# Softmax denominators of the last attention layer: direct accumulation for the last two key tiles of each row block, later issue of the pair-summed matmuls, and a small shift in the vector engine's schedule

A Trainium2 kernel in raw Bass, reviewed for correctness before it was run.

## The reference

~~~python
import numpy as np
import jax
import jax.numpy as jnp
def _softmax(x, axis=-1):
    return jax.nn.softmax(x, axis=axis)
def _gelu(x):
    return jax.nn.gelu(x, approximate=True)
def _silu(x):
    return jax.nn.silu(x)
def _sigmoid(x):
    return jax.nn.sigmoid(x)
def _layernorm(x, axis=-1, eps=1e-05):
    m = jnp.mean(x, axis=axis, keepdims=True)
    v = jnp.var(x, axis=axis, keepdims=True)
    return (x - m) / jnp.sqrt(v + eps)
def _scatter_add(tgt, idx, src, axis=0):
    return tgt.at[idx].add(src)
def _segment_sum(src, seg, n):
    return jax.ops.segment_sum(src, seg, n)
kernel_name = 'mk_gnn_resnorm_d4_gnn_r8_66909f'
def setup_inputs(seed: int=0):
    np.random.seed(seed)
    _w = jnp.asarray
    def _rec_inputs():
        import jax
        import jax.numpy as jnp
        _gk = jax.random.key(seed)
        x = -0.0002117 + 1 * jax.random.normal(jax.random.fold_in(_gk, 1), (1250, 512), jnp.float32)
        src = jax.random.randint(jax.random.fold_in(_gk, 2), (20000,), 0, 1250, jnp.int32)
        dst = jax.random.randint(jax.random.fold_in(_gk, 3), (20000,), 0, 1250, jnp.int32)
        _o = jnp.argsort(dst, stable=True)
        src = src[_o]
        dst = dst[_o]
        edge_attr_8 = 0.0012443 + 1.0001 * jax.random.normal(jax.random.fold_in(_gk, 11), (20000, 8), jnp.float32)
        edge_type_2 = jax.random.randint(jax.random.fold_in(_gk, 13), (20000,), 0, 2, jnp.int32)
        edge_weight = jax.random.uniform(jax.random.fold_in(_gk, 14), (20000,), jnp.float32, 0.0, 0.999999)
        return (x, src, dst, edge_attr_8, edge_type_2, edge_weight)
    x, src, dst, edge_attr_8, edge_type_2, edge_weight = _rec_inputs()
    def _L0_gnn_setup():
        import jax, jax.numpy as jnp
        import numpy as np
        N_NODES = 6250
        N_EDGES = 200000
        IN_F = 512
        OUT_F = 512
        key = jax.random.key(seed)
        k1, k2, k3, k4, k5 = jax.random.split(key, 5)
        input = jax.random.normal(k1, (N_NODES, IN_F), dtype=jnp.float32)
        edge_index = jax.random.randint(k2, (2, N_EDGES), 0, N_NODES, dtype=jnp.int64)
        edge_vals = jax.random.uniform(k3, (N_EDGES,), dtype=jnp.float32)
        stdv = 1.0 / np.sqrt(OUT_F)
        weight = jax.random.uniform(k4, (IN_F, OUT_F), dtype=jnp.float32, minval=-stdv, maxval=stdv)
        bias = jax.random.uniform(k5, (OUT_F,), dtype=jnp.float32, minval=-stdv, maxval=stdv)
        return {'input': input, 'edge_index': edge_index, 'edge_vals': edge_vals, 'weight': weight, 'bias': bias}
    _L0_gnn_all = _L0_gnn_setup()
    _L0_gnn_in = {k: v for k, v in _L0_gnn_all.items() if k in ('weight', 'bias')}
    del _L0_gnn_all
    def _L1_gnn_setup():
        import jax, jax.numpy as jnp
        import numpy as np
        NUM_RELATIONS = 2
        NUM_BASES = 30
        HIDDEN = 512
        N_NODES = 1250
        N_EDGES = 20000
        def rgcn_gate_layer(x, row, col, edge_type, basis, att, gate_w, root, bias):
            H = x.shape[1]
            w = jnp.einsum('rb,bio->rio', att, basis)
            x_j = x[col]
            msgs = []
            for r in range(NUM_RELATIONS):
                gate = jax.nn.sigmoid(x_j @ gate_w[r, :, 0])
                msgs.append(gate[:, None] * x_j @ w[r])
            msg = jnp.where((edge_type == 0)[:, None], msgs[0], msgs[1])
            agg = jax.ops.segment_sum(msg, row, num_segments=x.shape[0])
            return agg + x @ root + bias
        key = jax.random.key(seed)
        ks = jax.random.split(key, 16)
        H, R, B = (HIDDEN, NUM_RELATIONS, NUM_BASES)
        bound = 1.0 / np.sqrt(B * H)
        u = lambda k, shape: jax.random.uniform(k, shape, jnp.float32, -bound, bound)
        inp = {'x': jax.random.normal(ks[0], (N_NODES, H), jnp.float32), 'edge_index': jax.random.randint(ks[1], (2, N_EDGES), 0, N_NODES, jnp.int32), 'edge_type': jax.random.randint(ks[2], (N_EDGES,), 0, R, jnp.int32), 'basis1': u(ks[3], (B, H, H)), 'att1': u(ks[4], (R, B)), 'gate_w1': u(ks[5], (R, H, 1)), 'root1': u(ks[6], (H, H)), 'bias1': u(ks[7], (H,)), 'basis2': u(ks[8], (B, H, H)), 'att2': u(ks[9], (R, B)), 'gate_w2': u(ks[10], (R, H, 1)), 'root2': u(ks[11], (H, H)), 'bias2': u(ks[12], (H,))}
        return inp
    _L1_gnn_all = _L1_gnn_setup()
    _L1_gnn_in = {k: v for k, v in _L1_gnn_all.items() if k in ('basis1', 'att1', 'gate_w1', 'root1', 'bias1', 'basis2', 'att2', 'gate_w2', 'root2', 'bias2')}
    del _L1_gnn_all
    def _L2_gnn_setup():
        import jax, jax.numpy as jnp
        import numpy as np
        NUM_NODES = 6250
        NUM_EDGES = 200000
        IN_C = 512
        OUT_C = 512
        key = jax.random.key(seed)
        k1, k2, k3, k4 = jax.random.split(key, 4)
        x = jax.random.normal(k1, (NUM_NODES, IN_C), dtype=jnp.float32)
        edge_index = jax.random.randint(k2, (2, NUM_EDGES), 0, NUM_NODES, dtype=jnp.int64)
        lim = 1.0 / np.sqrt(IN_C)
        W = jax.random.uniform(k3, (OUT_C, IN_C), dtype=jnp.float32, minval=-lim, maxval=lim)
        b = jax.random.uniform(k4, (OUT_C,), dtype=jnp.float32, minval=-lim, maxval=lim)
        return {'x': x, 'edge_index': edge_index, 'W': W, 'b': b}
    _L2_gnn_all = _L2_gnn_setup()
    _L2_gnn_in = {k: v for k, v in _L2_gnn_all.items() if k in ('W', 'b')}
    del _L2_gnn_all
    def _L3_gnn_setup():
        import jax, jax.numpy as jnp
        import numpy as np
        N = 2500
        E = 40000
        D = 512
        H = 8
        DK = D // H
        key = jax.random.key(seed)
        ks = jax.random.split(key, 12)
        x = jax.random.normal(ks[0], (N, D), jnp.float32)
        rows = jnp.sort(jax.random.randint(ks[1], (E,), 0, N))
        cols = jax.random.randint(ks[2], (E,), 0, N)
        edge_index = jnp.stack([rows, cols]).astype(jnp.int32)
        att_bias = jax.random.normal(ks[3], (E, H), jnp.float32)
        s = float(1.0 / np.sqrt(D))
        Wq = jax.random.normal(ks[4], (D, D), jnp.float32) * s
        Wk = jax.random.normal(ks[5], (D, D), jnp.float32) * s
        Wv = jax.random.normal(ks[6], (D, D), jnp.float32) * s
        Wo = jax.random.normal(ks[7], (D, D), jnp.float32) * s
        bq = jnp.zeros((D,), jnp.float32)
        bk = jnp.zeros((D,), jnp.float32)
        bv = jnp.zeros((D,), jnp.float32)
        bo = jnp.zeros((D,), jnp.float32)
        return dict(x=x, edge_index=edge_index, att_bias=att_bias, Wq=Wq, bq=bq, Wk=Wk, bk=bk, Wv=Wv, bv=bv, Wo=Wo, bo=bo)
    _L3_gnn_all = _L3_gnn_setup()
    _L3_gnn_in = {k: v for k, v in _L3_gnn_all.items() if k in ('Wq', 'bq', 'Wk', 'bk', 'Wv', 'bv', 'Wo', 'bo')}
    del _L3_gnn_all
    return {'x': x, 'src': src, 'dst': dst, 'edge_attr_8': edge_attr_8, 'edge_type_2': edge_type_2, 'edge_weight': edge_weight, 'L0_gnn_weight': _L0_gnn_in['weight'], 'L0_gnn_bias': _L0_gnn_in['bias'], 'L1_gnn_basis1': _L1_gnn_in['basis1'], 'L1_gnn_att1': _L1_gnn_in['att1'], 'L1_gnn_gate_w1': _L1_gnn_in['gate_w1'], 'L1_gnn_root1': _L1_gnn_in['root1'], 'L1_gnn_bias1': _L1_gnn_in['bias1'], 'L1_gnn_basis2': _L1_gnn_in['basis2'], 'L1_gnn_att2': _L1_gnn_in['att2'], 'L1_gnn_gate_w2': _L1_gnn_in['gate_w2'], 'L1_gnn_root2': _L1_gnn_in['root2'], 'L1_gnn_bias2': _L1_gnn_in['bias2'], 'L2_gnn_W': _L2_gnn_in['W'], 'L2_gnn_b': _L2_gnn_in['b'], 'L3_gnn_Wq': _L3_gnn_in['Wq'], 'L3_gnn_bq': _L3_gnn_in['bq'], 'L3_gnn_Wk': _L3_gnn_in['Wk'], 'L3_gnn_bk': _L3_gnn_in['bk'], 'L3_gnn_Wv': _L3_gnn_in['Wv'], 'L3_gnn_bv': _L3_gnn_in['bv'], 'L3_gnn_Wo': _L3_gnn_in['Wo'], 'L3_gnn_bo': _L3_gnn_in['bo']}
def reference(x, src, dst, edge_attr_8, edge_type_2, edge_weight, L0_gnn_weight, L0_gnn_bias, L1_gnn_basis1, L1_gnn_att1, L1_gnn_gate_w1, L1_gnn_root1, L1_gnn_bias1, L1_gnn_basis2, L1_gnn_att2, L1_gnn_gate_w2, L1_gnn_root2, L1_gnn_bias2, L2_gnn_W, L2_gnn_b, L3_gnn_Wq, L3_gnn_bq, L3_gnn_Wk, L3_gnn_bk, L3_gnn_Wv, L3_gnn_bv, L3_gnn_Wo, L3_gnn_bo):
    import jax
    import jax.numpy as jnp
    def _L0_gnn_ref(input, edge_index, edge_vals, weight, bias):
        import jax, jax.numpy as jnp
        import numpy as np
        N_NODES = 6250
        N_EDGES = 200000
        IN_F = 512
        OUT_F = 512
        support = jnp.matmul(input, weight)
        dst, src = (edge_index[0], edge_index[1])
        messages = support[src] * edge_vals[:, None]
        output = jax.ops.segment_sum(messages, dst, num_segments=input.shape[0])
        return output + bias
    def _L1_gnn_ref(x, edge_index, edge_type, basis1, att1, gate_w1, root1, bias1, basis2, att2, gate_w2, root2, bias2):
        import jax, jax.numpy as jnp
        import numpy as np
        NUM_RELATIONS = 2
        NUM_BASES = 30
        HIDDEN = 512
        N_NODES = 1250
        N_EDGES = 20000
        def rgcn_gate_layer(x, row, col, edge_type, basis, att, gate_w, root, bias):
            H = x.shape[1]
            w = jnp.einsum('rb,bio->rio', att, basis)
            x_j = x[col]
            msgs = []
            for r in range(NUM_RELATIONS):
                gate = jax.nn.sigmoid(x_j @ gate_w[r, :, 0])
                msgs.append(gate[:, None] * x_j @ w[r])
            msg = jnp.where((edge_type == 0)[:, None], msgs[0], msgs[1])
            agg = jax.ops.segment_sum(msg, row, num_segments=x.shape[0])
            return agg + x @ root + bias
        row, col = (edge_index[0], edge_index[1])
        h = jax.nn.relu(rgcn_gate_layer(x, row, col, edge_type, basis1, att1, gate_w1, root1, bias1))
        out = rgcn_gate_layer(h, row, col, edge_type, basis2, att2, gate_w2, root2, bias2)
        return out
    def _L2_gnn_ref(x, edge_index, W, b):
        import jax, jax.numpy as jnp
        import numpy as np
        NUM_NODES = 6250
        NUM_EDGES = 200000
        IN_C = 512
        OUT_C = 512
        num_nodes = x.shape[0]
        src = edge_index[0]
        tar = edge_index[1]
        feat = jnp.einsum('ni,oi->no', x, W) + b
        ones_e = jnp.ones((src.shape[0],), dtype=feat.dtype)
        deg = jax.ops.segment_sum(ones_e, src, num_segments=num_nodes) + 1.0
        deg_inv_sqrt = jnp.where(deg > 0, deg ** (-0.5), 0.0)
        w = deg_inv_sqrt[src] * deg_inv_sqrt[tar]
        msgs = w[:, None] * feat[tar]
        out = jax.ops.segment_sum(msgs, src, num_segments=num_nodes)
        out = out + feat * (1.0 / deg)[:, None]
        return out
    def _L3_gnn_ref(x, edge_index, att_bias, Wq, bq, Wk, bk, Wv, bv, Wo, bo):
        import jax, jax.numpy as jnp
        import numpy as np
        N = 2500
        E = 40000
        D = 512
        H = 8
        DK = D // H
        n = x.shape[0]
        rows, cols = (edge_index[0], edge_index[1])
        q = (x @ Wq + bq).reshape(n, H, DK)
        k = (x @ Wk + bk).reshape(n, H, DK)
        v = (x @ Wv + bv).reshape(n, H, DK)
        scale = 1.0 / jnp.sqrt(jnp.asarray(DK, x.dtype))
        logits = jnp.einsum('ehd,ehd->eh', q[rows] * scale, k[cols]) + att_bias
        row_max = jax.ops.segment_max(logits, rows, num_segments=n)
        p = jnp.exp(logits - row_max[rows])
        denom = jax.ops.segment_sum(p, rows, num_segments=n)
        att = p / denom[rows]
        y = jax.ops.segment_sum(att[:, :, None] * v[cols], rows, num_segments=n)
        out = y.reshape(n, H * DK) @ Wo + bo
        return out
    edge_index = jnp.stack([src, dst])
    x = _layernorm(x + _L0_gnn_ref(x, edge_index, edge_weight, L0_gnn_weight, L0_gnn_bias), axis=-1)
    x = _layernorm(x + _L1_gnn_ref(x, edge_index, edge_type_2, L1_gnn_basis1, L1_gnn_att1, L1_gnn_gate_w1, L1_gnn_root1, L1_gnn_bias1, L1_gnn_basis2, L1_gnn_att2, L1_gnn_gate_w2, L1_gnn_root2, L1_gnn_bias2), axis=-1)
    x = _layernorm(x + _L2_gnn_ref(x, edge_index, L2_gnn_W, L2_gnn_b), axis=-1)
    x = _layernorm(x + _L3_gnn_ref(x, edge_index, edge_attr_8, L3_gnn_Wq, L3_gnn_bq, L3_gnn_Wk, L3_gnn_bk, L3_gnn_Wv, L3_gnn_bv, L3_gnn_Wo, L3_gnn_bo), axis=-1)
    return x
_drawn_inputs = setup_inputs
def setup_inputs(seed=0):
    import zlib
    import numpy as np
    out = dict(_drawn_inputs(seed))
    spreads = {'L3_gnn_bq': (0.0, 0.281),
     'L3_gnn_bk': (0.0, 0.8),
     'L3_gnn_bv': (0.0, 0.1),
     'L3_gnn_bo': (0.0, 0.1)}
    factors = {'L1_gnn_basis1': 8.0,
     'L1_gnn_att1': 8.0,
     'L1_gnn_gate_w1': 8.0,
     'L1_gnn_root1': 8.0,
     'L1_gnn_bias1': 8.0,
     'L1_gnn_basis2': 8.0,
     'L1_gnn_att2': 8.0,
     'L1_gnn_gate_w2': 8.0,
     'L1_gnn_root2': 5.854,
     'L1_gnn_bias2': 8.0}
    for name, (base, spread) in spreads.items():
        noise = np.random.default_rng([zlib.crc32(name.encode()), seed]).standard_normal(out[name].shape)
        drawn = base * np.exp(spread * noise) if base else spread * noise
        out[name] = jnp.asarray(drawn.astype(out[name].dtype))
    for name, factor in factors.items():
        out[name] = (out[name] * factor).astype(out[name].dtype)
    return out
~~~

## The kernel before

This version passed the check below.

Parts that the change does not touch are left out, as marked.

~~~python
from contextlib import ExitStack
import concourse.bass as bass
from concourse import mybir
F32 = mybir.dt.float32
F16 = mybir.dt.float16
BF16 = mybir.dt.bfloat16
I32 = mybir.dt.int32
ALU = mybir.AluOpType
ACT = mybir.ActivationFunctionType
AX = mybir.AxisListType
P = 128
NODES = 1250
NT = -(-NODES // P)
NN = NT * P
D = 512
FT = D // P
EDGES = 20000
EC = 125
CH = EDGES // EC
HALF = CH // 2
HEADS = 8
DK = D // HEADS
BASES = 30
BJ = BASES * FT
RELS = 2
EPS = 1e-5
CW = 32
TT = NN // CW
MA = 4
MH = CW * MA
PIECES = [(0, 512), (512, 1024), (1024, NN)]
HOTS = 8
FIXED = 4
MORE = 2
BIG = 1e30
QUADS = 2
RB = 256
NRB = NN // RB
STEPS = QUADS * NRB * NT
MSCALE = 64.0
LAST = NODES - (NT - 1) * P
REAL = [(0, 512), (512, 1024), (1024, NODES)]
MIXES = P // 4
BC = 8
GC = 2
BATCHES = CH // BC
BSCALE = 32768.0
DUMP = NN * NN
BIASES = ["b0", "bias1", "bias2", "b2", "bv", "bo"]
ZF = 40
ZS = 1
ZE = 3
ZB = 24
ZK = 8
M0 = 8
def gnn_resnorm(nc, a, out):
    ctx = ExitStack()
    with ctx:
        def sb(name, shape, dt):
            return ctx.enter_context(nc.sbuf_tensor(name, shape, dt))
        def sem(name):
            return ctx.enter_context(nc.semaphore(name))
        def dram(name, shape, dt):
            return nc.dram_tensor(name, shape, dt, kind="Internal").ap()
# ... lines 65 to 69 left out
        XX = sb("XX", [P, NT * D + FT * NN], F32)
        X = XX[:, 0:NT * D].rearrange("p (k f) -> p k f", k=NT)
        XT = XX[:, NT * D:].rearrange("p (f n) -> p f n", f=FT)
# ... lines 73 to 75 left out
        W = sb("W", [P, 3, FT, D], F32)
# ... lines 77 to 91 left out
        CT = R1[:, :].rearrange("p (r k n) -> p r k n", r=2, k=NT)
# ... lines 93 to 149 left out
        SUPS = [[w_b[:, k * D // 2:(k + 1) * D // 2].bitcast(F16) for k in range(NT)],
# ... lines 151 to 155 left out
        XTP = r3[:, 0:NT * D].rearrange("p (k f n) -> p k f n", k=NT, f=FT)
# ... lines 157 to 162 left out
        brow = r2[:, o:o + 2 * D].rearrange("p (a n) -> p a n", a=2)
        assert o + 2 * D <= NT * NN - 16 * D
        XT16 = XX[:, NT * D:].bitcast(F16).rearrange("p (q f n) -> p q f n", q=2, f=FT)
        W16 = w_b.bitcast(F16).rearrange("p (s q f n) -> p s q f n", s=3, q=2, f=FT)
        SUP = r3[:, 0:NT * D].bitcast(F16).rearrange("p (q k f) -> p q k f", q=2, k=NT)
        Z = r3.bitcast(F16).rearrange("p (r q k f) -> p r q k f", r=RELS, q=2, k=NT)
# ... lines 169 to 172 left out
        BASIS_FIRST = [four(r2, NT * NN - (4 - n) * 4 * D) for n in range(4)]
# ... lines 174 to 183 left out
        SPLITS = [(whole(0), 2), (whole(2 * FT * D), 2), (whole(3 * FT * D), 0), (whole(4 * FT * D), 1),
                  (whole(0), 2), (whole(FT * D), 0)]
        o = 5 * FT * D
        HT = r2[:, o:o + D]
# ... lines 188 to 191 left out
        BM = r2[:, 0:GC * BC * EC // 2].bitcast(F16).rearrange("p (c e) -> p c e", c=BC)
        BMW = r2[:, GC * BC * EC // 2:GC * BC * EC].bitcast(F16).rearrange("p (c e) -> p c e", c=BC)
        BK = r2[:, FT * D:FT * D + 2 * BC * EC].rearrange("p (s n) -> p s n", s=2)
        o = FT * D
        def tmp2(n):
            nonlocal o
            o += n
            assert o <= 2 * FT * D
            return r2[:, o - n:o]
        bsrc_c = tmp2(2 * EC).bitcast(I32).rearrange("p (g e) -> p g e", g=2)
# ... lines 202 to 207 left out
        KEPT = 2 * HEADS * NN // 2 + NN // 2 + RB
        o = KEPT
        def kept(n):
            nonlocal o
            o += n
            assert o <= NT * NN
            return r2[:, o - n:o]
        attr = kept(CH * HEADS).rearrange("p (c h) -> p c h", h=HEADS)
# ... lines 216 to 236 left out
        QHH = halves(r2, 0, P)
        QL = halves(r2, 1, DK + 1)
        KHD = halves(r2, 1, P)[DK:P]
        KHL = halves(r3, 0, P)
        KH = halves(r3, 1, DK + 1)
        half = NT * NN // 2
        VA = r1f[:, 0:NT * D].rearrange("p (k h e) -> p k h e", k=NT, h=HEADS)
# ... lines 244 to 252 left out
        o1 += NT
        rden = r1f[:, o1:o1 + QUADS * RB].rearrange("p (q r) -> p q r", q=QUADS)
        assert o1 + QUADS * RB <= half
        nmask = r1f[:, half:2 * half].bitcast(BF16).rearrange("p (i n) -> p i n", i=NT)
        o2 = HEADS * NN
        junk = r2[:, o2:o2 + NN // 2].bitcast(F16)
        negative = r2[0:DK, o2 + NN // 2 + P:o2 + NN // 2 + P + DK // 2].bitcast(F16)
        yT = XX[:, NT * D:NT * D + FT * RB].rearrange("p (f n) -> p f n", f=FT)
        o3 = NT * D + FT * RB
        y16 = XX[:, o3:o3 + FT * RB].bitcast(F16).rearrange("p (q f n) -> p q f n", q=2, f=FT)
        o3 += FT * RB
        def pair_major(region):
            return region.rearrange("p (g r u) -> p g r u", g=2, u=2)
        BW = 4 * RB
        BR = [w_b[:, 0:2 * BW], w_b[:, 2 * BW:4 * BW], XX[:, o3:o3 + 2 * BW]]
        NB = len(BR)
        o3 += 2 * BW
        SR = [pair_major(r) for r in (XX[:, o3:o3 + BW], r2[:, KEPT:KEPT + BW])]
        assert o3 + BW <= NT * D + FT * NN and KEPT + BW <= NT * NN
        Wo16 = r1f[:, half:half + FT * D].bitcast(F16).rearrange("p (q f n) -> p q f n", q=2, f=FT)
        o4 = half + FT * D
        ER = [pair_major(r1f[:, o4 + s * BW:o4 + (s + 1) * BW]) for s in range(4)]
        assert FT * D + 4 * BW <= half
        Wo = W[:, 2, :, :]
        PS = ctx.enter_context(nc.psum_tensor("PS", [P, 8, 512], F32))
# ... lines 278 to 373 left out
        v_made = sem("v_made")
        mt_done = sem("mt_done")
        nmask_made = sem("nmask_made")
        s_done = sem("s_done")
        s_used = sem("s_used")
        mxk_made = sem("mxk_made")
        mxt_done = sem("mxt_done")
        mx_made = sem("mx_made")
        mx_out = [sem(f"mx_out{q}") for q in range(QUADS)]
        mrow_in = [sem(f"mrow_in{q}") for q in range(QUADS)]
        kone_made = sem("kone_made")
        wo_in = sem("wo_in")
        bias_rd = [sem(f"bias_rd{i}") for i in range(NB)]
        st_done = sem("st_done")
        e_made = sem("e_made")
        p_made = sem("p_made")
        sum_made = sem("sum_made")
        pv_done = sem("pv_done")
        den_read = sem("den_read")
        den_first_read = sem("den_first_read")
        rden_made = sem("rden_made")
        y_read = sem("y_read")
        y_made = sem("y_made")
        yh_made = sem("yh_made")
        yl_made = sem("yl_made")
        woh_made = sem("woh_made")
        wol_made = sem("wol_made")
        p_done = sem("p_done")
        r_made = sem("r_made")
        stats_made = sem("stats_made")
        std4_made = sem("std4_made")
        shift_made = sem("shift_made")
        rows_made = sem("rows_made")
        out_sem = sem("out_sem")
        block = ctx.enter_context(nc.Block())
        def within(v, least, most):
            return nc.s_assert_within(v, least, most,
# ... lines 411 to 426 left out
        THREE = [(0, 0), (1, 0), (0, 1)]
        ZRELS = {1: RELS, 2: RELS, 3: 1}
        Z0 = {1: 0, 2: RELS * NT, 3: 2 * RELS * NT}
        NORMS = {0: 0, 2: 1, 3: 2}
        ZBATCH = 8
# ... lines 432 to 449 left out
        def lessened(o_, t):
            return [6 * (o_ + 1) + n for n, at in enumerate((4, 7, 9, 12, 15, 17)) if at == t and o_ < FT - 1]
        turns = [("q", g) for g in range(6)] + [("v", 0)]
        turns += [w for o_ in range(FT) for t in range(2 * NT) for w in finished(o_, t)] + [("m", 1)]
        turn_bank = [4, 5, 6, 7, 4, 5] + [6 + s % 2 for s in range(6, len(turns))]
        def BANK_OF(kind, g):
            return turn_bank[turns.index((kind, g))]
        def TURNED(i):
            return PS[:, 2 * (i % 2):2 * (i % 2) + 2, :].rearrange("p a b -> p (a b)").bitcast(F16)
        def mixes_of(i):
            ends = (M0, M0 + 1, M0 + 4, M0 + 7, M0 + 10, M0 + 13, M0 + 16, M0 + 20, MIXES, MIXES, MIXES)
            return range(ends[i], ends[i + 1])
        def SUM_BANK(s, i):
            return 6 if (s, i) == (0, 0) else 4 + i % 2
        def GATHERED(b):
            return 0 if b < NT else 2
        def MIXED(m):
            return 2 if m % 2 == 0 else 5 if m < M0 else 0 if m < MIXES else 1
        def bias_at(n):
            return b16[32 * (n % 4):32 * (n % 4) + 2, n // 4, :], ones16[32 * (n % 4):32 * (n % 4) + 2, :]
        ORDER = [(t, q) for q in range(QUADS) for t in range(2)]
        ORDER += [(t, q) for t in range(2, NRB * NT - 2) for q in range(QUADS)]
        ORDER += [(t, q) for q in range(QUADS) for t in range(NRB * NT - 2, NRB * NT)]
        PAIRS = [(ORDER.index((t - 1, q)), n) for n, (t, q) in enumerate(ORDER) if t % 2]
        assert all(0 < b - a <= 2 for a, b in PAIRS)
        def pair_of(n):
            return [n in pair for pair in PAIRS].index(True)
        def closes(n):
            return ORDER[n][0] % 2 == 1
        def steps_done(rb, q):
            return ORDER.index((rb * NT + NT - 1, q)) + 1
        def PROJECTED(i):
            return 0 if i == NT - 1 else 7
        def width(rb):
            return min(RB, NODES - rb * RB)
        @block.sync
        def _(sp):
            sp.dma_start(dcm_i[0:HALF, :, :], a["dst_c"].rearrange("(g c) e -> c g e", g=2)).then_inc(ends_in, 16)
            sp.dma_start(src_i, a["src_t"]).then_inc(edges_in, 16)
            sp.dma_start(dst_i, a["dst_t"]).then_inc(edges_in, 16)
            sp.dma_start(typ_i, a["type_t"]).then_inc(edges_in, 16)
            sp.dma_start(wgt, a["weight_t"]).then_inc(edges_in, 16)
            for i in range(2):
                sp.dma_start(gw[:, i, :, :], a[f"gate_w{i + 1}_t"].rearrange("p (t r) -> p t r", r=RELS)).then_inc(
                    small_in, 16)
            sp.dma_start(qkb[:, 0, :], a["bq_t"]).then_inc(small_in, 16)
            sp.dma_start(qkb[:, 1, :], a["bk_t"]).then_inc(small_in, 16)
            sp.wait_ge(brow_zero, 1)
            for n, name in enumerate(BIASES):
                sp.dma_start(brow[32 * (n % 4):32 * (n % 4) + 2, n // 4, :],
                             a[name].rearrange("(u n) -> u n", u=1).broadcast_to([2, D])).then_inc(small_in, 16)
# ... lines 501 to 620 left out
            for t in range(NB, NRB * NT):
                sp.wait_ge(p_made, max(n + 1 for n in range(STEPS) if ORDER[n][0] == t - NB))
                load_bias(t)
            for i in range(NT):
# ... lines 625 to 632 left out
        def _(pool):
            pool.memset(brow, 0.0).then_inc(brow_zero, 1)
            pool.iota(iota16, [[1, NN]], base=0, channel_multiplier=0,
                      allow_small_or_imprecise_dtypes=True).then_inc(const, 1)
            pool.iota(pidx[:, :], [[0, 1]], base=0, channel_multiplier=1,
                      allow_small_or_imprecise_dtypes=True).then_inc(const, 1)
            pool.iota(jpi[:, 0:1], [[0, 1]], base=0, channel_multiplier=1).then_inc(const, 1)
            pool.memset(ident[:, :], 0.0).then_inc(const, 1)
            pool.memset(ident16[:, :], 0.0).then_inc(const, 1)
            pool.memset(upper[:, :], 1.0).then_inc(const, 1)
            pool.memset(ones[:, :], 1.0).then_inc(const, 1)
            pool.memset(ones16[:, :], 1.0).then_inc(const, 1)
            pool.memset(eps, EPS).then_inc(const, 1)
# ... lines 646 to 679 left out
            pool.iota(bramp, [[-1, GC * EC]], base=GC * EC, channel_multiplier=0,
                      allow_small_or_imprecise_dtypes=True).then_inc(bramp_made, 1)
            pool.wait_ge(zero_out, 16 * ZF)
            for b in range(BATCHES):
# ... lines 684 to 687 left out
                for c in range(b * BC, (b + 1) * BC):
                    if c and c % GC == 0:
                        pool.wait_ge(scattered, 16 * c)
                    pool.indirect_dma_start(bias_d, bass.IndirectOffsetOnAxis(ap=idx[:, c:c + 1], axis=0),
                                            attr[:, c, :], None, bounds_check=DUMP + GC * P - 1, oob_is_err=True,
                                            compute_op=ALU.add).then_inc(scattered, 16)
        CONST = 12
        SMALL_LOADS = 4 + len(BIASES)
        @block.vector
        def _(dve):
            V = nc.vector
# ... lines 699 to 714 left out
            V.tensor_reduce(ext[0:HALF, 0:2], dcm[0:HALF, :, :], AX.X, ALU.min)
            step(V.tensor_reduce(ext[0:HALF, 2:4], dcm[0:HALF, :, :], AX.X, ALU.max))
            for q in range(4):
                ins = V.tensor_scalar(diag4[0:HALF, q, :], ident[0:HALF, 0:HALF], ext[0:HALF, q:q + 1], None, ALU.mult)
# ... lines 719 to 868 left out
            for k in range(1, NT):
# ... lines 870 to 880 left out
                if k == 5:
                    V.tensor_reduce(bmax[0:EC, :], attr[0:EC, :, :].rearrange("p c h -> p h c"), AX.X,
                                    ALU.max).then_inc(bmax_made, 1)
                    for e in range(GC):
                        V.tensor_scalar(own_ramp[:, e:e + 1], pidx, -1.0, float((GC - e) * EC), ALU.mult, ALU.add)
# ... lines 886 to 892 left out
                if k == 7:
                    dve.wait_ge(bmt_done, 1)
                    step(V.tensor_reduce(bmax1[0:HEADS, :], mm_out(7, EC, HEADS), AX.X, ALU.max))
                    V.tensor_scalar(diag8[0:HEADS, :], ident[0:HEADS, 0:HEADS], bmax1[0:HEADS, :], None,
                                    ALU.mult).then_inc(bdiag_made, 1)
# ... lines 898 to 902 left out
            def matched(b, lows=()):
# ... lines 904 to 921 left out
                low()
                step(V.tensor_reduce(first[0:EC, :], BMW[0:EC, :, :], AX.X, ALU.max))
                low()
                step(V.tensor_scalar(bhl[0:EC, :, 0:HEADS], attr[0:EC, cs, :], BSCALE, None, ALU.mult))
# ... lines 926 to 999 left out
            def row_max(idx):
# ... lines 1001 to 1003 left out
                V.tensor_tensor_reduce(out=junk[:, 0:NODES],
                                       in0=PS[:, b0:b0 + 3, :].rearrange("p a b -> p (a b)")[:, 0:NODES],
                                       in1=nmask[:, i, 0:NODES], scale=1.0, scalar=-3e38, op0=ALU.add, op1=ALU.max,
                                       accum_out=mx[:, h // 4, i, h % 4:h % 4 + 1]).then_inc(s_used, 1)
                dve.wait_ge(s_used, idx + 1)
# ... lines 1009 to 1025 left out
            max_kept(1)
            max_turned(1)
            def weigh(n):
                t, q = ORDER[n]
                dve.wait_ge(e_made, n + 1)
                dve.wait_ge(bias_rd[t % NB], 16 * (t // NB + 1))
                w = width(t // NT)
                for g in range(2):
                    p = ER[n % 4][:, g, 0:w, :]
                    b = BR[t % NB].rearrange("p (r g u) -> p g r u", g=HEADS // 2, u=2)[:, 2 * q + g, 0:w, :]
                    ins = V.scalar_tensor_tensor(p, p, BIG, b, ALU.min, ALU.mult)
                ins.then_inc(p_made, 1)
            def weights_added(n):
                k = pair_of(n)
                first, second = PAIRS[k]
                w = width(ORDER[n][0] // NT)
                dve.wait_ge(p_made, second + 1)
                if k >= 2:
                    dve.wait_ge(pv_done, PAIRS[k - 2][1] + 1)
                V.tensor_tensor(SR[k % 2][:, :, 0:w, :], ER[first % 4][:, :, 0:w, :], ER[second % 4][:, :, 0:w, :],
                                ALU.add).then_inc(sum_made, 1)
            def denominators(rb):
                dve.wait_ge(pv_done, QUADS * NT * (rb + 1))
                if rb:
                    dve.wait_ge(y_made, QUADS * rb)
                w = width(rb)
                V.tensor_scalar(rden[:, :, 0:w], PS[:, 6, :].rearrange("p (q r) -> p q r", q=QUADS)[:, :, 0:w], 1e-30,
                                None, ALU.max).then_inc(den_read, 1)
            def last_denominators(q):
                rb = NRB - 1
                dve.wait_ge(pv_done, steps_done(rb, q))
                w = width(rb)
                V.tensor_scalar(rden[:, q, 0:w], PS[:, 6, q * RB:q * RB + w], 1e-30, None,
                                ALU.max).then_inc(den_read if q else den_first_read, 1)
                if q == 0:
                    dve.wait_ge(den_first_read, 1)
            def inverted(rb, q, half):
                lo, hi = half * RB // 2, min((half + 1) * RB // 2, width(rb))
                if (rb, q) != (NRB - 1, 0):
                    dve.wait_ge(den_read, rb + 1)
                V.reciprocal(rden[:, q, lo:hi], rden[:, q, lo:hi]).then_inc(rden_made, 1)
            def divided(rb, q):
# ... lines 1068 to 1083 left out
                V.tensor_tensor(X[:, i, :], mm_out(PROJECTED(i), D), X[:, i, :], ALU.add).then_inc(r_made, 1)
                dve.wait_ge(r_made, i + 1)
                step(V.bn_stats(bns, X[:, i, :]))
                V.bn_aggr(mvs[:, i, :], bns).then_inc(stats_made, 1)
            def inverses(k, lo, hi):
                dve.wait_ge(std4_made, k + 1)
                step(V.reciprocal(rstds[:, lo:hi], rstds[:, lo:hi]))
            def normalised(lo, hi):
                for i in range(lo, hi):
                    V.tensor_scalar(X[:, i, :], X[:, i, :], mvs[:, i, 0:1], rstds[:, i:i + 1], ALU.subtract,
                                    ALU.mult).then_inc(x_made, 1)
            for n in range(STEPS):
                rb, m = divmod(n, QUADS * NT)
                weigh(n)
                if closes(n):
                    weights_added(n)
                if rb and m == 1:
                    denominators(rb - 1)
                if rb and m in (2, 3, 6, 8):
                    inverted(rb - 1, m // 6, m in (3, 8))
                if rb and m in (4, 9):
                    divided(rb - 1, m // 9)
                if rb and m in (7, 12):
                    y_low(rb - 1, m // 12)
                if rb == 0 and m in (9, 12, 15, 18):
                    wo_low(m // 3 - 3)
                if rb and m in (15, 19):
                    residual(2 * (rb - 1) + (m == 19))
                if n == STEPS - 2:
                    last_denominators(0)
            early = 2 * (NRB - 1)
            for q in range(QUADS):
                if q:
                    last_denominators(q)
                for half in range(2):
                    inverted(NRB - 1, q, half)
                divided(NRB - 1, q)
            inverses(0, 0, early)
            V.scalar_tensor_tensor(shifts[:, 0:early], mvs[:, 0:early, 0], -1.0, rstds[:, 0:early], ALU.mult,
                                   ALU.mult).then_inc(shift_made, 1)
            y_low(NRB - 1, QUADS - 1)
            residual(early)
            residual(early + 1)
            inverses(1, early, NT)
            normalised(early, NT)
        @block.scalar
        def _(act):
            S = nc.scalar
# ... lines 1132 to 1173 left out
            for i in range(NT + 1):
# ... lines 1175 to 1178 left out
                if i >= 2:
                    if i - 2 < M0:
                        first_mix_high(i - 2)
                    if i >= 3:
                        first_mix_low(i - 3)
            assert M0 == NT - 2
            act.wait_ge(tab_in, 32)
            act.wait_ge(pad_zero, 1)
# ... lines 1187 to 1352 left out
            def y_kept(rb, q):
                n = rb * QUADS + q
                act.wait_ge(pv_done, steps_done(rb, q))
                w = width(rb)
                if rb:
                    act.wait_ge(yl_made, n - 1)
                S.activation(yT[:, 2 * q:2 * q + 2, 0:w],
                             PS[:, 4 + q, :].rearrange("p (e r) -> p e r", e=2)[:, :, 0:w], ACT.Copy).then_inc(y_read, 1)
            def y_high(rb, q):
                act.wait_ge(y_made, rb * QUADS + q + 1)
                if rb:
                    act.wait_ge(p_done, 2 * rb)
                S.activation(y16[:, 0, 2 * q:2 * q + 2, :], yT[:, 2 * q:2 * q + 2, :],
                             ACT.Copy).then_inc(yh_made, 1)
            def wo_high(f):
                act.wait_ge(wo_in, 16)
                S.activation(Wo16[:, 0, f, :], Wo[:, f, :], ACT.Copy).then_inc(woh_made, 1)
            for n in range(STEPS):
                rb, m = divmod(n, QUADS * NT)
                act.wait_ge(st_done, n + 1)
                if n >= 4:
                    act.wait_ge(pv_done, n - 3)
                    act.wait_ge(sum_made, pair_of(n - 4) + 1)
                w = width(rb)
                S.activation(ER[n % 4][:, :, 0:w, :].rearrange("p g r u -> p g u r"),
                             PS[:, 2 * (n % 2):2 * (n % 2) + 2, :].rearrange("p a (e r) -> p a e r", e=2)[:, :, :, 0:w],
                             ACT.Exp, scale=DK ** -0.5).then_inc(e_made, 1)
                if rb and m in (0, 1):
                    y_kept(rb - 1, m)
                if rb and m in (6, 11):
                    y_high(rb - 1, m // 11)
                if rb == 0 and m in (8, 11, 14, 17):
                    wo_high((m - 8) // 3)
            def deviations(k, lo, hi):
                act.wait_ge(stats_made, hi)
                S.activation(rstds[:, lo:hi], mvs[:, lo:hi, 1], ACT.Sqrt, bias=eps).then_inc(std4_made, 1)
            y_kept(NRB - 1, 0)
            deviations(0, 0, 2 * (NRB - 1))
            y_kept(NRB - 1, 1)
            y_high(NRB - 1, QUADS - 1)
            act.wait_ge(shift_made, 1)
# ... lines 1394 to 1398 left out
        def _(pe):
            T = nc.tensor
            pe.wait_ge(const, CONST)
            pe.wait_ge(ready, 1)
            T.matmul(mm_out(0, 4 * HALF, TT), ones[0:HALF, 0:TT], diag4[0:HALF, :, :].rearrange("p a b -> p (a b)"),
                     start=True, stop=True).then_inc(ext_t, 1)
            def mix(m):
                layer = m // MIXES
# ... lines 1407 to 1412 left out
                for c in range(4):
                    ins = T.matmul(PS[32 * c:32 * c + RELS * FT, MIXED(m), :],
                                   attbd[0:BJ, layer, :, :].rearrange("p r j -> p (r j)"),
                                   BASIS(m)[0:BJ, c, :], start=True, stop=True, skip_group_check=True)
                ins.then_inc(w_done, 1)
            def first_mix_less(m):
                pe.wait_ge(wh_made, m + 1)
                T.matmul(mm_out(MIXED(m), D), minus16[:, :], WST(m)[:, m % 2, 0, :], start=False, stop=True,
                         skip_group_check=True).then_inc(w_less, 1)
            def first_support(i):
                if i % (NT // 2) == 0:
# ... lines 1424 to 1429 left out
            def first_less(i):
                pe.wait_ge(suph_made, i + 1)
                T.matmul(mm_out(6 + i % 2, D), minus16[:, :], SUPS[0][i], start=False, stop=True,
                         skip_group_check=True).then_inc(sup_less, 1)
            pe.wait_ge(w0_in, 16)
            pe.wait_ge(minus_made, 1)
            for i in range(NT + 1):
                if i < NT:
                    first_support(i)
                if i == 1:
                    pe.wait_ge(ready, 2)
                    T.matmul(mm_out(3, 1, TT), upper[0:TT, :], visits[0:TT, :], start=True, stop=True).then_inc(ext_t, 1)
                if i >= 1:
                    first_less(i - 1)
# ... lines 1444 to 1455 left out
            def fix(t4, j):
                pe.wait_ge(copied, t4 * 4 + (j + 1))
                for b, (p0, p1) in enumerate(REAL):
                    ins = T.matmul(mm_out(3 * (j % 2) + b, p1 - p0), fix16[:, :], stage16[:, j, p0:p1], start=False,
                                   stop=True, skip_group_check=True)
                ins.then_inc(fixed_up, 1)
            visited = pe.alloc_register("visited")
# ... lines 1463 to 1465 left out
            def build(j, t4, first):
                lo, begin, end = range_of(pe, ranges[j % 2])
                def visit(c, hots, first, pieces=range(3)):
                    for b in pieces:
                        p0, p1 = REAL[b]
                        ins = T.matmul(mm_out(3 * (j % 2) + b, p1 - p0),
                                       own[0:EC, bass.ds(c, 1), :, :].rearrange("p c m w -> p (c m w)"),
                                       hots(p0, p1), start=first, stop=True, skip_group_check=True)
                    return ins
                def fixed(m, pieces=range(3)):
# ... lines 1476 to 1480 left out
                with pe.Fori(begin, end) as c:
                    v = pe.snap(visited, min_val=0, max_val=TT * CH)
                    pe.wait_ge(more_made, v + 1)
                    visit(c, lambda p0, p1: flat(more[0:EC, bass.ds(v & (MORE - 1), 1), p0:p1]),
                          False).then_inc(more_used, 1)
                    pe.reg_add(visited, visited, 1)
                fixed(1, range(1))
# ... lines 1488 to 1514 left out
            def gates(layer, i):
# ... lines 1516 to 1518 left out
                if i == ZBATCH:
                    pe.wait_ge(gate_made, 2 * layer + 1)
                for n, (p, q) in enumerate(THREE):
                    for f in range(FT):
                        ins = T.matmul(PS[:, 3, RELS * i:RELS * (i + 1)], XT16[:, p, f, i * P:(i + 1) * P],
                                       gw16[:, q, layer, f, :], start=n == 0 and f == 0, stop=n == 2 and f == FT - 1)
                ins.then_inc(gate_done, 1)
            def z_tile(s, k):
                pe.wait_ge(xt_made, (s - 1) * NT + k + 1)
                for r in range(ZRELS[s]):
# ... lines 1529 to 1533 left out
                    if s == 3:
                        bias, one = bias_at(3)
                        terms.append((one, bias))
                    for n, (lhs, rhs) in enumerate(terms):
                        ins = T.matmul(mm_out(zi % 2, D), lhs, rhs, start=n == 0, stop=n == len(terms) - 1)
                    ins.then_inc(zz_done, 1)
# ... lines 1540 to 1555 left out
            def out_tile(s, i, mixes=()):
# ... lines 1557 to 1577 left out
                if s and i == 0:
                    pe.wait_ge(zl_made, Z0[s] + ZRELS[s] * (NT - 1))
                for n, (lhs, rhs) in enumerate(terms):
                    if (s, i) == (0, 0):
                        last_rows(n)
# ... lines 1583 to 1602 left out
            for k in range(2, NT):
# ... lines 1604 to 1607 left out
                if k == 8:
                    pe.wait_ge(bdiag_made, 1)
                    T.matmul(mm_out(6, HEADS, EC), ones[0:HEADS, 0:EC], diag8[0:HEADS, :], start=True,
                             stop=True).then_inc(bmb_done, 1)
            def summed(b):
                pe.wait_ge(bhl_made, b + 1)
# ... lines 1614 to 1666 left out
            def turn_free(kind, g):
                s = turns.index((kind, g))
                held = [r for r in range(s) if turn_bank[r] == turn_bank[s]]
                if held:
# ... lines 1671 to 1695 left out
            def less_high(g):
# ... lines 1697 to 1699 left out
                for e in range(2):
                    ins = T.matmul(PS[DK * e:DK * (e + 1), BANK_OF("q", g), 0:hi - lo], negative,
                                   (QHH, KHL)[which][0:DK, 2 * o_ + e, lo:hi], start=False, stop=True,
                                   skip_group_check=True)
                ins.then_inc(ql_done, 1)
            def values(i, n):
# ... lines 1706 to 1709 left out
                for f in range(FT):
                    T.matmul(mm_out(bank, D), XT16[:, p, f, i * P:(i + 1) * P], W16[:, 0, q, f, :],
                             start=n == 0 and f == 0, stop=False)
                if n == 2:
                    bias, one = bias_at(4)
                    T.matmul(mm_out(bank, D), one, bias, start=False, stop=True).then_inc(v_done, 1)
            def neighbours(i):
                if i >= 2:
# ... lines 1718 to 1721 left out
            def max_scores(idx):
# ... lines 1723 to 1729 left out
                lower = (QHH[DK:P, h, cols], KHD[:, h, :])
                for b, (lo, hi) in enumerate(REAL):
                    queries, keys = lower if (idx + b) % 2 else upper
                    ins = T.matmul(mm_out(3 * (idx % 2) + b, hi - lo), queries, keys[:, lo:hi], start=True, stop=True)
                ins.then_inc(s_done, 1)
            def max_turned(q):
# ... lines 1736 to 1780 left out
            def scores(n):
                t, q = ORDER[n]
                rb, j = divmod(t, NT)
                if n >= 2:
# ... lines 1785 to 1789 left out
                w = width(rb)
                cols = slice(rb * RB, rb * RB + w)
                for i in range(4):
                    h = 4 * q + i
                    for k, (key, query) in enumerate(((KHL, QHH), (KH, QL))):
                        ins = T.matmul(PS[:, 2 * (n % 2) + i // 2, (i % 2) * RB:(i % 2) * RB + w],
                                       key[:, h, j * P:(j + 1) * P], query[:, h, cols], start=k == 0, stop=k == 1)
                ins.then_inc(st_done, 1)
            def weighted(n):
                t, q = ORDER[n]
                rb, j = divmod(t, NT)
                w = width(rb)
                pe.wait_ge(p_made, n + 1)
                if j == 0 and rb:
                    pe.wait_ge(y_read, QUADS * (rb - 1) + q + 1)
                for e in range(2):
                    for i in range(4):
                        ins = T.matmul(PS[32 * i:32 * i + 32, 4 + q, e * RB:e * RB + w],
                                 VA[:, j, 4 * q + i, 32 * e:32 * e + 32], ER[n % 4][:, i // 2, 0:w, i % 2],
                                 start=j == 0 and e == 0, stop=j == NT - 1, skip_group_check=True)
                if closes(n):
                    if j == 1 and rb:
                        pe.wait_ge(den_read, rb)
                    if n == STEPS - 1:
                        pe.wait_ge(den_first_read, 1)
                    ins = denominator(n)
                ins.then_inc(pv_done, 1)
            def denominator(n):
                t, q = ORDER[n]
                rb, j = divmod(t, NT)
                w = width(rb)
                k = pair_of(n)
                pe.wait_ge(sum_made, k + 1)
                for i in range(4):
                    ins = T.matmul(PS[32 * i:32 * i + 32, 6, q * RB:q * RB + w], ones[:, 0:32],
                                   SR[k % 2][:, i // 2, 0:w, i % 2],
                                   start=j == 1 and q == 0, stop=j == NT - 1, skip_group_check=True)
                return ins
            def projected_bias(i):
                bias, one = bias_at(5)
                T.matmul(mm_out(PROJECTED(i), D), one, bias, start=True, stop=False)
            def projected_heads(i, q):
                at = i % 2 * P
                for t in range(2 * q, 2 * q + 2):
                    T.matmul(mm_out(PROJECTED(i), D), yT[:, t, at:at + P], Wo[:, t, :], start=False, stop=False)
            def projected(i):
                pe.wait_ge(yl_made, QUADS * (i // 2 + 1))
                if i:
                    pe.wait_ge(r_made, i)
                projected_bias(i)
                projected_halves(i, range(FT))
            def projected_halves(i, fs):
                at = i % 2 * P
                terms = [(y16[:, p, f, at:at + P], Wo16[:, q, f, :]) for p, q in THREE for f in fs]
                for n, (y, w) in enumerate(terms):
                    ins = T.matmul(mm_out(PROJECTED(i), D), y, w, start=False, stop=n == len(terms) - 1)
                ins.then_inc(p_done, 1)
            pe.wait_ge(kone_made, 1)
            pe.wait_ge(k_copied, 16 * FT)
            pe.wait_ge(qkl_made, 6 * FT)
            scores(0)
            max_turned(1)
            scores(1)
            pe.wait_ge(v_made, NT)
            pe.wait_ge(mx_made, 2)
            for n in range(STEPS):
                rb, m = divmod(n, QUADS * NT)
                if n % 2 == 0 and n + 2 < STEPS:
                    scores(n + 2)
                    scores(n + 3)
                weighted(n)
                if n == QUADS * NT:
                    pe.wait_ge(wo_in, 16)
                    pe.wait_ge(wol_made, FT)
                if rb and m in (13, 17):
                    projected(2 * (rb - 1) + (m == 17))
            last = range(2 * (NRB - 1), NT)
            pe.wait_ge(r_made, last[0])
            pe.wait_ge(e_made, STEPS - 1)
            for i in last:
                projected_bias(i)
            pe.wait_ge(y_made, QUADS * (NRB - 1) + 1)
            for i in last:
                projected_heads(i, 0)
            pe.wait_ge(yl_made, QUADS * (NRB - 1) + 1)
            for i in last:
                projected_halves(i, range(FT // 2, FT))
def kernel(**inputs):
    import numpy as np
    import concourse.bacc as bacc
    from concourse.bass_utils import run_bass_kernel_spmd
    nc = bacc.Bacc("TRN2", target_bir_lowering=False, num_devices=1)
    i = {k: np.asarray(v) for k, v in inputs.items()}
    def tiles(w):
# ... lines 1884 to 1917 left out
    for name, v in laid.items():
        arrays[f"in_{name}"] = np.ascontiguousarray(v)
        aps[name] = nc.dram_tensor(f"in_{name}", v.shape, mybir.dt.from_np(v.dtype), kind="ExternalInput").ap()
    out = nc.dram_tensor("out", (NODES, D), F32, kind="ExternalOutput").ap()
# ... lines 1922 to 1925 left out
~~~

## The change

The vector engine no longer adds the weights of key tiles 8 and 9 of each row block. The tensor engine accumulates those denominators straight from `ER`, while the first eight tiles still go through pair sums in `SR`. Each pair-summed denominator matmul moves behind a later `weighted` step, so the tensor engine need not stall on a fresh sum, and it gets its own semaphore `den_done`. The reciprocals and one residual are respaced to fit the lighter vector load.

~~~diff
--- before.py
+++ after.py
@@ -388,8 +388,9 @@
         e_made = sem("e_made")
         p_made = sem("p_made")
         sum_made = sem("sum_made")
         pv_done = sem("pv_done")
+        den_done = sem("den_done")
         den_read = sem("den_read")
         den_first_read = sem("den_first_read")
         rden_made = sem("rden_made")
         y_read = sem("y_read")
@@ -469,14 +470,20 @@
             return b16[32 * (n % 4):32 * (n % 4) + 2, n // 4, :], ones16[32 * (n % 4):32 * (n % 4) + 2, :]
         ORDER = [(t, q) for q in range(QUADS) for t in range(2)]
         ORDER += [(t, q) for t in range(2, NRB * NT - 2) for q in range(QUADS)]
         ORDER += [(t, q) for q in range(QUADS) for t in range(NRB * NT - 2, NRB * NT)]
-        PAIRS = [(ORDER.index((t - 1, q)), n) for n, (t, q) in enumerate(ORDER) if t % 2]
+        SUMMED = NT - 2
+        PAIRS = [(ORDER.index((t - 1, q)), n) for n, (t, q) in enumerate(ORDER) if t % 2 and t % NT < SUMMED]
         assert all(0 < b - a <= 2 for a, b in PAIRS)
+        def summed_up(n):
+            return ORDER[n][0] % NT < SUMMED
         def pair_of(n):
             return [n in pair for pair in PAIRS].index(True)
         def closes(n):
-            return ORDER[n][0] % 2 == 1
+            return summed_up(n) and ORDER[n][0] % 2 == 1
+        def denominators_after(n):
+            return [c for c in range(max(n - 2, 0), n) if closes(c)] if n % 2 else []
+        assert [c for n in range(STEPS) for c in denominators_after(n)] == [b for _, b in PAIRS]
         def steps_done(rb, q):
             return ORDER.index((rb * NT + NT - 1, q)) + 1
         def PROJECTED(i):
             return 0 if i == NT - 1 else 7
@@ -1040,9 +1047,9 @@
                 first, second = PAIRS[k]
                 w = width(ORDER[n][0] // NT)
                 dve.wait_ge(p_made, second + 1)
                 if k >= 2:
-                    dve.wait_ge(pv_done, PAIRS[k - 2][1] + 1)
+                    dve.wait_ge(den_done, k - 1)
                 V.tensor_tensor(SR[k % 2][:, :, 0:w, :], ER[first % 4][:, :, 0:w, :], ER[second % 4][:, :, 0:w, :],
                                 ALU.add).then_inc(sum_made, 1)
             def denominators(rb):
                 dve.wait_ge(pv_done, QUADS * NT * (rb + 1))
@@ -1098,17 +1105,17 @@
                 if closes(n):
                     weights_added(n)
                 if rb and m == 1:
                     denominators(rb - 1)
-                if rb and m in (2, 3, 6, 8):
-                    inverted(rb - 1, m // 6, m in (3, 8))
+                if rb and m in (2, 4, 5, 8):
+                    inverted(rb - 1, m // 5, m in (4, 8))
                 if rb and m in (4, 9):
                     divided(rb - 1, m // 9)
                 if rb and m in (7, 12):
                     y_low(rb - 1, m // 12)
                 if rb == 0 and m in (9, 12, 15, 18):
                     wo_low(m // 3 - 3)
-                if rb and m in (15, 19):
+                if rb and m in (16, 19):
                     residual(2 * (rb - 1) + (m == 19))
                 if n == STEPS - 2:
                     last_denominators(0)
             early = 2 * (NRB - 1)
@@ -1371,9 +1378,10 @@
                 rb, m = divmod(n, QUADS * NT)
                 act.wait_ge(st_done, n + 1)
                 if n >= 4:
                     act.wait_ge(pv_done, n - 3)
-                    act.wait_ge(sum_made, pair_of(n - 4) + 1)
+                    if summed_up(n - 4):
+                        act.wait_ge(sum_made, pair_of(n - 4) + 1)
                 w = width(rb)
                 S.activation(ER[n % 4][:, :, 0:w, :].rearrange("p g r u -> p g u r"),
                              PS[:, 2 * (n % 2):2 * (n % 2) + 2, :].rearrange("p a (e r) -> p a e r", e=2)[:, :, :, 0:w],
                              ACT.Exp, scale=DK ** -0.5).then_inc(e_made, 1)
@@ -1806,26 +1814,29 @@
                     for i in range(4):
                         ins = T.matmul(PS[32 * i:32 * i + 32, 4 + q, e * RB:e * RB + w],
                                  VA[:, j, 4 * q + i, 32 * e:32 * e + 32], ER[n % 4][:, i // 2, 0:w, i % 2],
                                  start=j == 0 and e == 0, stop=j == NT - 1, skip_group_check=True)
-                if closes(n):
-                    if j == 1 and rb:
-                        pe.wait_ge(den_read, rb)
-                    if n == STEPS - 1:
+                if not summed_up(n):
+                    if n == STEPS - 2:
                         pe.wait_ge(den_first_read, 1)
-                    ins = denominator(n)
+                    for i in range(4):
+                        ins = T.matmul(PS[32 * i:32 * i + 32, 6, q * RB:q * RB + w], ones[:, 0:32],
+                                       ER[n % 4][:, i // 2, 0:w, i % 2], start=False, stop=j == NT - 1,
+                                       skip_group_check=True)
                 ins.then_inc(pv_done, 1)
             def denominator(n):
                 t, q = ORDER[n]
                 rb, j = divmod(t, NT)
                 w = width(rb)
                 k = pair_of(n)
+                if j == 1 and rb:
+                    pe.wait_ge(den_read, rb)
                 pe.wait_ge(sum_made, k + 1)
                 for i in range(4):
                     ins = T.matmul(PS[32 * i:32 * i + 32, 6, q * RB:q * RB + w], ones[:, 0:32],
                                    SR[k % 2][:, i // 2, 0:w, i % 2],
-                                   start=j == 1 and q == 0, stop=j == NT - 1, skip_group_check=True)
-                return ins
+                                   start=j == 1 and q == 0, stop=False, skip_group_check=True)
+                ins.then_inc(den_done, 1)
             def projected_bias(i):
                 bias, one = bias_at(5)
                 T.matmul(mm_out(PROJECTED(i), D), one, bias, start=True, stop=False)
             def projected_heads(i, q):
@@ -1857,8 +1868,10 @@
                 if n % 2 == 0 and n + 2 < STEPS:
                     scores(n + 2)
                     scores(n + 3)
                 weighted(n)
+                for c in denominators_after(n):
+                    denominator(c)
                 if n == QUADS * NT:
                     pe.wait_ge(wo_in, 16)
                     pe.wait_ge(wol_made, FT)
                 if rb and m in (13, 17):
~~~

## The check

The check is the build for the chip, then a run in the instruction-level simulator with its race detector on. The run must end, and the outputs must be finite and agree with the reference within bounds. The ways it can end:

A. it passes
B. a data race: two accesses to the same memory (SBUF, PSUM or DRAM) that nothing orders, a PSUM bank conflict among them
C. a semaphore race: a wait that different increments can meet, or an increment or clear that is not ordered with a wait and can change what the wait sees
D. deadlock or hang: instructions wait on each other for ever, whether the build finds the cycle, the simulator stops, or the run times out
E. NaN or inf turns up in an output or on the way
F. wrong values: finite, but they differ from the reference by more than the check allows
G. a read of memory that was never written or still holds another tile's data, or an access out of bounds
H. the build refuses the kernel: no space, an operand or instruction that the hardware rules do not allow, or a check of the builder such as low-precision accumulation
I. the chip stops the program with an error

## The review, before the run

**Order of steps.** With `NT`=10, `NRB`=5 and `STEPS`=100, the `ORDER` list holds:
- n=94 is (47,0) and n=95 is (47,1).
- n=96 is (48,0) and n=97 is (49,0).
- n=98 is (48,1) and n=99 is (49,1).

`SUMMED`=8, so each row block has eight pairs, 40 in all. The closing steps are 1, 3, 6, 7, 10, 11, 14, 15, then 22, 23 and so on to 94, 95. The denominators run after steps 3, 5, 7, 9, 11, 13, 15, 17, and so on to 95 and 97.

**`SR` reuse.** Pair k waits `den_done >= k-1`, so the matmuls of pair k-2 have finished. The assert keeps the denominators in pair order. No cycle: pair 2 (step 6) needs the denominator after step 3, and pair 5 (step 11) needs the one after step 9. The last pair (step 95) needs the one after step 93. Safe.

**`ER` reuse.** The exponential of step n waits `pv_done >= n-3`, which now covers the direct denominator reads. Where n-4 is summed it also waits `sum_made`. Safe.

**Accumulation flags.** Bank 6 is opened by `start=j==1 and q==0` on each 32-partition quadrant. The first matmul for q=1 finds its bits clear and overwrites. The direct matmuls for j=8 and j=9 use `start=False` after that and add. The last pair of each block (j=7) is issued before the block's final step, so `pv_done` covers the whole sum. Values are right apart from fp32 rounding order.

**Bank 6 between row blocks.** `denominators(rb)` reads after `pv_done >= 20(rb+1)`. The next write to bank 6 is `denominator` with j==1, which waits `den_read >= rb`. For blocks 0 to 3 no denominator is left over past the final step, because that of m=15 goes out after m=17. Safe.

**Respaced vector work.** `inverted` at m=2, 4, 5, 8 gives (0, first), (0, second), (1, first), (1, second). Both halves for q=0 come before `divided` at m=4 in the same trip. The residual at m=16 follows the projection issued at m=13 and precedes the one at m=17, which waits `r_made`. Safe.

**Bank 6 in the last row block.** This is the place that deserves the least trust. Here q=0 finishes two steps before q=1. `last_denominators(0)` waits `steps_done(4, 0)` = 98, which `weighted(97)` supplies, and then reads `PS[:, 6, 0:226]` on all partitions.

Before the change, the next write to bank 6 was in step 99, guarded by `pe.wait_ge(den_first_read, 1)`. Now that guard sits in the direct path, at n == `STEPS - 2` = 98.

But `denominators_after(97)` covers c in {95, 96}, and `closes(95)` is true, since 47 % 10 = 7 and 47 is odd. So directly after `weighted(97)` has raised `pv_done` to 98, the tensor engine runs `denominator(95)`. That writes `PS[32*i:32*i+32, 6, 256:482]` in all four quadrants.

Its waits do not order it against the read. The `den_read` wait applies only at j==1, and here j is 7. `sum_made >= 40` was met back at the vector engine's step 95. Nothing waits on `den_first_read` before this write, and the reader does not wait on `den_done`.

The columns are disjoint, but bank and quadrants are the same. The Trainium skill's PSUM page says a TensorE write and a VectorE read of one bank and quadrant collide even at different columns.

They also overlap in time. The vector engine needs only `weigh(98)` before it parks on `pv_done >= 98`, while the tensor engine is still in the 12 matmuls of step 97. Both then go at once.

**Deadlock at the end.** Step 98 waits `den_first_read`. The vector engine raises it after `weigh(98)` and `pv_done` 98, both of which are available. No hang.

**Build.** One more semaphore is allocated, and the operand shapes match those already used. Low risk.

Chances: A 8%, B 84%, C 2%, D 2%, E 0.5%, F 1.5%, G 0.5%, H 1%, I 0.5%.

Forecast: B.

## The result

The version failed with a data race.

~~~text
PsumBankConflict: PSUM bank conflict (core 0): DVE READ(PS) and the earlier PE WRITE(PS) both use PSUM bank 6, partitions 0-31, and nothing orders them: the earlier instruction is PE instruction #6762 and engine DVE is only synchronized with PE instructions through #6761. Two engines may not access one 2048-byte PSUM bank within the same 32-partition quadrant at the same time, reads included and whether or not their bytes overlap (here partitions 0-31 on PE and 0-127 on DVE): the bank is one single-ported RAM per partition and the hardware does not arbitrate. On trn2 the NEFF runs to completion and NRT reports TRAINIUM_NC_ERROR_TYPE_PSUM_COLLISION (NRT_EXEC_COMPLETED_WITH_ERR, code 1004), a colliding read can return corrupted data and a colliding Activation or DVE write is mostly dropped; measured for every pairing of a PE write, an Activation read or write and a DVE read or write in one block, clean across quadrants and across banks. Order the two with a semaphore wait, or put them on different banks. (neuron-cc's scheduler fences such pairs, in a pass concourse does not run; Tile serializes the accesses to each PSUM bank.)
Prior Instruction I-13388 :  PE Matmult wait:S[sum_made]>=40 out=[dt.float32@PS_set+3328:[[4096, 32], [1, 226]]] in=[dt.float32@R2_set+11136:[[12800, 128], [2, 226]], dt.float32@ones_set:[[128, 128], [1, 32]]] start_tensor_calc=False stop_tensor_calc=False tile_size=(128, 32) tile_position=(0, 0) 
Current Instruction I-4040 : DVE TensorScalarPtr wait:S[pv_done]>=98 out=[dt.float32@R1_set+5448:[[12800, 128], [1, 226]]] in=[dt.float32@PS_set+3072:[[4096, 128], [1, 226]], 0.000000000000000000000000000001] op0=AluOpType.max reverse0=False op1=AluOpType.bypass reverse1=False apply_transpose=False is_tensor_scalar_addr=False is_scalar_tensor_tensor=False is_tensor_tensor_scan=False negate_second_output=False  update:S[den_first_read]++1
~~~

## The repair

A later version passed the same check. Against the failing version:

~~~diff
--- before.py
+++ after.py
@@ -475,19 +475,21 @@
         PAIRS = [(ORDER.index((t - 1, q)), n) for n, (t, q) in enumerate(ORDER) if t % 2 and t % NT < SUMMED]
         assert all(0 < b - a <= 2 for a, b in PAIRS)
         def summed_up(n):
             return ORDER[n][0] % NT < SUMMED
         def pair_of(n):
             return [n in pair for pair in PAIRS].index(True)
         def closes(n):
             return summed_up(n) and ORDER[n][0] % 2 == 1
         def denominators_after(n):
-            return [c for c in range(max(n - 2, 0), n) if closes(c)] if n % 2 else []
+            if n % 2 == 0 or n >= STEPS - 3:
+                return []
+            return [c for c in range(max(n - 2, 0), n if n < STEPS - 5 else n + 1) if closes(c)]
         assert [c for n in range(STEPS) for c in denominators_after(n)] == [b for _, b in PAIRS]
         def steps_done(rb, q):
             return ORDER.index((rb * NT + NT - 1, q)) + 1
         def PROJECTED(i):
             return 0 if i == NT - 1 else 7
         def width(rb):
             return min(RB, NODES - rb * RB)
         @block.sync
         def _(sp):
~~~

## Why

**Step order.** With `NT`=10, `NRB`=5 and `QUADS`=2 there are 100 steps. By `ORDER`, step 94 is (47,0), 95 is (47,1), 96 is (48,0), 97 is (49,0), 98 is (48,1) and 99 is (49,1). In the last row block the first head group therefore finishes at step 97, two steps before the second. `last_denominators(0)` uses that lead. It waits `pv_done` for `steps_done(4, 0)` = 98 and then reads bank 6.

**The cause.** The change moves each pair-summed denominator behind a later step:

`return [c for c in range(max(n - 2, 0), n) if closes(c)] if n % 2 else []`

For n=97 the range is {95, 96}. `closes(95)` is true, since 47 is odd and 47 % 10 = 7, so `denominator(95)` follows `weighted(97)`. The last matmul of `weighted(97)` raises `pv_done` to 98. The read is released there, while the next tensor instruction writes the same bank.

The message agrees on every number:
- The write waits `S[sum_made]>=40`, the sum of the last of 40 pairs, which closes at step 95.
- Its output offset 3328 is 6 × 512 + 256, so it is the second head group's columns. Its width 226 is 1250 − 1024.
- The read starts at 3072, column 0 of bank 6. It waits `S[pv_done]>=98` and updates `den_first_read`, which only the q=0 branch does.
- The vector engine is synchronized through instruction #6761 and the write is #6762, just as the first matmul of `denominator(95)` comes right after the one that completes the count.

Nothing else orders the pair. `denominator` waits `den_read` only when j is 1, and here j is 7. The tensor engine awaits `den_first_read` only inside `weighted(98)`, which comes later in its order; the vector engine's own wait on it follows the read. The vector engine's last wait on `den_done` before the read asked for 38, which covers the pairs up to step 91. The report names partitions 0-31; the other three matmuls of that loop have the same lack of order.

Before the change, step 99 held the next bank 6 write after step 97, and `den_first_read` guarded it.

**The repair.** Its two conditions work together:
- `if n % 2 == 0 or n >= STEPS - 3:` leaves nothing after step 97.
- The range end `n if n < STEPS - 5 else n + 1` makes the range after step 95 {93, 94, 95}, so both 94 and 95 are issued there.

The second is needed because the `assert` on the list of denominators would fail if step 95's were dropped. `denominator(95)` now precedes `weighted(96)` and `weighted(97)` in tensor order, so `pv_done >= 98` covers it. That orders the two accesses; it does not merely quiet the check. Steps below 95 get the same lists as before. The price is that the tensor engine waits at step 95 for a sum just requested; how long is not measured.

No hang follows: that sum waits on `p_made` 96 and `den_done` 38, both reached earlier in tensor order. Every changed line bears on the fault. The respaced reciprocals, the moved residual, the direct matmuls and `den_done` stayed as they were, and the later version passed.

**Not settled.** The failing run stopped at this pair, so it does not show whether its values would have been right. The columns are disjoint, so no byte is shared. Waiting on `den_first_read` before `denominator(95)` would also order the pair (not run).

## On a chip

It can do harm: the Trainium skill's PSUM page says that a TensorE write and a VectorE read of one bank and quadrant collide even at disjoint columns, end in status 1004 and mostly give the reader wrong data. Here that could put bad denominators into the first head group for some of the last 226 nodes. This rests on that page, the tool message and the code; whether the two accesses would meet in time on a chip is not run.

## The review in hindsight

The review was right, and the deciding step was to evaluate `denominators_after(97)` with real numbers. That put `denominator(95)` directly behind the matmul that raises `pv_done` to 98. It then went through each wait of that write (`den_read` only at j==1, `sum_made` 40 met earlier, `den_first_read` only later) and found none that orders it against `last_denominators(0)`. It also dismissed the disjoint columns as a defence. The tool named the same bank, the same two semaphore values and the same two engines.

One remark went further than the code shows: "They also overlap in time ... Both then go at once." Whether the vector engine is already parked when `pv_done` reaches 98 depends on timing that is not shown, and the report calls the write the earlier access. The forecast did not need it, since the missing order is enough.

## What to carry to other kernels

When a change delays an instruction past a semaphore increment, look again at every wait on that semaphore that used to cover the instruction. Evaluate the schedule function for the last trips by number, because a tail with a different step order can release a reader earlier than the steady loop does. On PSUM, compare by bank and 32-partition quadrant: disjoint columns do not excuse a missing wait. A guard placed at the first write after a read must move when another write becomes the first, unless that write is put ahead of the increment that releases the read or is ordered after the read by another wait.
